# A change to a kernel

A Trainium2 kernel in raw Bass. Each change is traced through the code before it is run; then its result is given, and at the end why.

## The inputs

From the reference program:

~~~python
kernel_name = 'mk_flamingo_gated_d2_seqx_r4_5ebe53'
~~~

The reference program's inputs, by name, type and shape:

~~~text
x: float32 [4, 512, 512]
itok_BxS_13_99985: int32 [4, 512]
ctx_2048: float32 [4, 512, 512]
g_xattn: float32 [2]
g_ffn: float32 [2]
L0_ffn_SU_ug: float32 [512]
L0_ffn_SU_dp: float32 [2048]
L0_ffn_Wscale_ug: float32 [4096]
L0_ffn_Wscale_dp: float32 [512]
L0_ffn_W_up: float32 [2048, 512]
L0_ffn_W_gate: float32 [2048, 512]
L0_ffn_W_down: float32 [512, 2048]
L1_xattn_w: float32 [512]
L1_xattn_u: float32 [512]
L1_ffn_gate_w: float32 [512, 8]
L1_ffn_w1: float32 [8, 512, 448]
L1_ffn_w2: float32 [8, 448, 512]
L1_ffn_w3: float32 [8, 512, 448]
L1_ffn_sw1: float32 [512, 448]
L1_ffn_sw2: float32 [448, 512]
L1_ffn_sw3: float32 [512, 448]
L1_ffn_expert_bias: float32 [8]
~~~

## The kernel

This version passes the check below. Parts that the changes do not touch are left out, as marked.

~~~python
import concourse.bass as bass
from concourse import mybir
from contextlib import ExitStack
ALU = mybir.AluOpType
ACT = mybir.ActivationFunctionType
AX = mybir.AxisListType
F32 = mybir.dt.float32
F32R = mybir.dt.float32r
I32 = mybir.dt.int32
P = 128
D = 512
DC = D // P
TOK = 2048
TT = TOK // P
# ... lines 15 to 36 left out
NT1 = 2 * TT + E1 - 1
# ... lines 38 to 49 left out
C_W = C_H + 3 * P
W_BANKS = (6, 7, 0, 1, 2, 3)
def program(nc, x, tok, ctx, g_xattn, g_ffn, su_ug, su_dp, wscale_ug, wscale_dp, w_up, w_gate, w_down,
            wkv_w, wkv_u, gate_w, w1, w2, w3, sw1, sw2, sw3, expert_bias, consts, out):
    es = ExitStack()
    with es:
# ... lines 56 to 58 left out
        xs1_dram = nc.dram_tensor("xs1_sorted", (NT1 * P, D), F32).ap()
        y1_dram = nc.dram_tensor("y1_all", ((TT + NT1) * P, D), F32).ap()
# ... lines 61 to 71 left out
        cst = keep("cst", [P, C_W])
# ... lines 73 to 108 left out
        W_AT = 3840
# ... lines 110 to 163 left out
        wst1, wst2, row, sel1, mask1, base1, nt1, tend1, tst1, tex1, tex1_i, tend1_i, slf, slw, slr, rsc = run(
# ... lines 165 to 167 left out
            ("slr", [P, 2, TT], I32), ("rsc", [P, 2, TT]))
# ... lines 169 to 176 left out
        fin_low, fin_high = run(W_AT, ("fin_low", [P, TT, D]), ("fin_high", [P, 8, D]))
        ident = cst[:, C_ID:C_ID + P]
        tri = cst[:, C_TRI:C_TRI + P]
        ones = cst[:, C_ONES:C_ONES + P]
# ... lines 181 to 186 left out
        s_zeroed = sem("s_zeroed")
# ... lines 188 to 300 left out
        s_x4 = sem("s_x4")
# ... lines 302 to 336 left out
        def _(sp):
            sp.dma_start(cst[:, 0:C_H], consts[:, 0:C_H]).then_inc(s_cst, 16)
# ... lines 339 to 345 left out
            sp.dma_start(cst[:, C_H:C_W], consts[:, C_H:C_W]).then_inc(s_ch, 16)
# ... lines 347 to 400 left out
            def store(t):
                sp.wait_ge(s_dy, t + 1)
                sp.dma_start(y1_dram[t * P:(t + 1) * P, :], dys[t % 2][:, :]).then_inc(s_dst[t % 2], 16)
# ... lines 404 to 415 left out
            sp.wait_ge(s_zeroed, 16 * 5)
            for t in range(TT + 2, TT + NT1 - 2):
                if t % 2 == 0 and t <= TT + 2 * TT:
                    wait(sp, s_sha, (t - TT - 2) // 2)
                    sp.dma_start(row[:, 0, :], y1_dram[(t - TT - 2) // 2 * P:((t - TT - 2) // 2 + 1) * P, :]).then_inc(s_shl, 16)
                load(t + 2)
                store(t - 2)
            for t in range(TT + NT1 - 4, TT + NT1):
                store(t)
            for t in range(0, TT, 2):
                sp.wait_ge(s_x4, t + 2)
# ... lines 427 to 429 left out
        def _(pool):
            pool.wait_ge(s_cst, 16)
            pool.memset(zero[:, :], 0.0).then_inc(s_zero, 1)
            def inv_std(n, q):
                pool.wait_ge(s_var, NT0 + n + 1)
                pool.tensor_tensor(rstd[:, 4 * q:4 * q + 4], vare[:, 4 * q:4 * q + 4],
                                   cst[:, C_HALF:C_HALF + 4], ALU.pow).then_inc(s_rstd, 1)
# ... lines 437 to 439 left out
            def gather(t):
                wait(pool, s_xn, t - 3)
                pool.indirect_dma_start(xg[:, t % 4, :], None, x_rows,
                                        bass.IndirectOffsetOnAxis(ap=from_i[:, t:t + 1], axis=0)).then_inc(s_xg[t % 4], 16)
# ... lines 444 to 446 left out
            for t in range(NT0):
                pool.wait_ge(s_var, t + 1)
                pool.tensor_tensor(rs0[:, t % 4:t % 4 + 1], va0[:, t % 4:t % 4 + 1], cst[:, C_HALF:C_HALF + 1], ALU.pow).then_inc(s_rstd, 1)
# ... lines 450 to 453 left out
            for q in range(NB):
                for i in range(4 * q, 4 * q + 4):
# ... lines 456 to 459 left out
                    pool.indirect_dma_start(yg[i % 4][:, :], None, y_dram,
                                            bass.IndirectOffsetOnAxis(ap=slot[:, i:i + 1], axis=0))\
                        .then_inc(s_yg[i % 4], 16)
            inv_std(NB - 1, NB - 1)
            def w_part(idx, p):
# ... lines 465 to 467 left out
                return w[bass.ds(idx - 1, 1), :, :].rearrange("e (k p) n -> p (e k) n", p=q)
            places = [0]
            def alone(idx):
                if not isinstance(idx, int) or idx > 2:
                    n = places[0] = places[0] + 1
                    pool.tensor_tensor(pace[:, n:n + 1], pace[:, 0:1], pace[:, 0:1], ALU.add)
# ... lines 474 to 544 left out
            def finish(n):
                pool.wait_ge(s_cn, n + 1)
                pool.tensor_tensor(cnum[:, :], cnum[:, :], cp[:, 0:512], ALU.add).then_inc(s_cna, 1)
                pool.wait_ge(s_cna, n + 1)
                pool.wait_ge(s_cd, n + 1)
                wait(pool, s_cr, n)
                pool.tensor_tensor(c_out(n)[:, :], cnum[:, :], ce[n % 2][:, 2, :], ALU.mult).then_inc(s_cy, 1)
            pool.wait_ge(s_zero, 1)
            values(0)
            for b in range(1, NB):
                inv_std(2 + 2 * b, b - 1)
                offset(2 + 2 * b, b - 1)
                if b == 3:
                    pool.wait_ge(s_gu, 3 * NK)
                    shared_high()
                    shared_raw(0)
                for c in range(DC):
                    n = DC * (b - 1) + c
                    limit(n)
                    values(n + 1)
                    finish(n)
                    if b == 1 and c < 3:
                        pool.dma_start(xs1_dram.rearrange("(q p r) (a d) -> q p (r a) d", p=P, q=3, d=P)[c],
                                       zero[:, :].unsqueeze(1).broadcast_to([P, NT1 // 3 * DC, P])).then_inc(s_zeroed, 16)
                    if b == 2 and c < 2:
                        pool.dma_start(y1_dram[(TT + E1 - 1) * P:, :].rearrange("(q p r) (a d) -> q p (r a) d", p=P, q=2, d=P)[c],
                                       zero[:, :].unsqueeze(1).broadcast_to([P, TT * DC, P])).then_inc(s_zeroed, 16)
                    if b == 3 and c < 3:
                        shared_low(c)
                        if c < 2:
                            shared_raw(c + 1)
                        else:
                            w_raw(1, 0)
                inv_std(3 + 2 * b, b - 1)
                offset(3 + 2 * b, b - 1)
            pool.memset(pace[:, :], 0.0).then_inc(s_zero, 1)
            pool.wait_ge(s_zero, 2)
            pool.wait_ge(s_zeroed, 16 * 5)
            inv_std(10, NB - 1)
            offset(10, NB - 1)
            for n in range(NU - DC, NU):
                limit(n)
                if n + 1 < NU:
                    values(n + 1)
                if n == NU - DC:
                    pool.wait_ge(s_bd, NG)
                    for p in range(3):
                        w_high(1, p, 0)
                finish(n)
                if n == NU - DC:
                    w_low(1, 0, 0)
            pool.wait_ge(s_co, NU)
            for p in range(1, 3):
                w_raw(1, p)
            inv_std(11, NB - 1)
            offset(11, NB - 1)
            for p in range(1, 3):
                w_low(1, p, 0)
            for p in range(3):
                w_raw(2, p)
            pool.wait_ge(s_slot1, 1)
            for t in range(TT):
                for k in range(2):
                    n = 2 * t + k
                    pool.wait_ge(s_row, n + 1)
                    pool.indirect_dma_start(xs1_dram, bass.IndirectOffsetOnAxis(ap=slw[:, k, t:t + 1], axis=0),
                                            rows_at[n % 8], None).then_inc(s_rsc[n % 8], 16)
            w_all(2, 1, TT, TT)
            def w_next(idx, slot, more=True):
                last = pool.value_load(tend1_i[0:1, bass.ds(idx - 3, 1)], min_val=1, max_val=NT1)
                w_all(idx, slot, last + TT, last + TT, more)
            with pool.Fori(3, E1 - 2, 2) as idx:
                w_next(idx, 0)
                w_next(idx + 1, 1)
            w_next(E1 - 1, 0)
            w_next(E1, 1, False)
            last = pool.value_load(tend1_i[0:1, E1 - 2:E1 - 1], min_val=1, max_val=NT1 - 1)
            half = (last + TT + 1) // 2
            for i in range(2):
                pool.wait_ge(s_dst[i], half * 16)
                alone(None)
            for t in range(TT):
                pool.indirect_dma_start(fin_low[:, t, :], None, y1_dram,
                                        bass.IndirectOffsetOnAxis(ap=slr[:, 0, t:t + 1], axis=0)).then_inc(s_yg[t % 4], 16)
            for i in range(2):
                pool.wait_ge(s_dst[i], 16 * ((TT + NT1 + 1 - i) // 2))
            for t in range(TT):
                if t >= 8:
                    pool.wait_ge(s_x4, t - 7)
                pool.indirect_dma_start(fin_high[:, t % 8, :], None, y1_dram,
                                        bass.IndirectOffsetOnAxis(ap=slr[:, 1, t:t + 1], axis=0)).then_inc(s_rsc[t % 8], 16)
        @block.scalar
        def _(act):
            act.dma_start(tok_raw[:, :], tok_v).then_inc(s_tok, 16)
            act.dma_start(gates_raw[:, 0:2], g_xattn.rearrange("(a n) -> a n", a=1).broadcast_to([P, 2])).then_inc(s_gl, 16)
            act.dma_start(gates_raw[:, 2:4], g_ffn.rearrange("(a n) -> a n", a=1).broadcast_to([P, 2])).then_inc(s_gl, 16)
            act.wait_ge(s_gl, 32)
            act.activation(gates[:, :], gates_raw[:, :], ACT.Tanh).then_inc(s_gate, 1)
            for j in range(E0 * DC):
                act.wait_ge(s_wT, j + 1)
                act.activation(wh[:, j, :], bank[W_BANKS[j % 6]][:, :], ACT.Copy).then_inc(s_wh, 1)
            act.dma_start(wrow[:, :], wscale_dp.rearrange("(a n) -> a n", a=1).broadcast_to([P, D])).then_inc(s_wrow, 16)
            def x_high(t):
                act.wait_ge(s_xT, t + 1)
                wait(act, s_up, t - 1)
                act.activation(xh[t % 2][:, :, :].rearrange("p k n -> p (k n)"), bank[0][:, :], ACT.Copy).then_inc(s_xh, 1)
            x_high(0)
            for t in range(NT0 + 2):
                if t + 1 < NT0:
                    x_high(t + 1)
                if t < NT0:
                    act.wait_ge(s_up, t + 1)
                    wait(act, s_mid, t - 1)
                    act.activation(sg[t % 2][:, :], bank[2 + t % 2][:, :], ACT.Silu).then_inc(s_sg, 1)
                if 1 <= t <= NT0:
                    act.wait_ge(s_mT, t)
                    wait(act, s_down, t - 2)
                    act.activation(hh[(t - 1) % 2][:, :, :].rearrange("p k n -> p (k n)"), bank[1][:, :], ACT.Copy).then_inc(s_hh, 1)
                if t >= 2:
                    act.wait_ge(s_down, t - 1)
                    wait(act, s_yst[t % 2], 16 * (t // 2 - 1))
                    act.activation(ysb[t % 2][:, :], bank[4 + t % 2][:, :], ACT.Copy).then_inc(s_y, 1)
                if t == 3:
                    act.wait_ge(s_tabT, 2)
                    act.activation(tab[:, :], bank[6][:, 0:T_ROWS], ACT.Copy).then_inc(s_tabc, 1)
                    act.wait_ge(s_tabc, 1)
                    act.mul(tab[:, T_SUG:T_SDP], tab[:, T_SUG:T_SDP], float(D) ** -0.5).then_inc(s_tabc, 1)
                    act.mul(tab[:, T_SDP:T_WUP], tab[:, T_SDP:T_WUP], float(F0) ** -0.5).then_inc(s_tabc, 1)
                    act.wait_ge(s_wrow, 16)
                    act.mul(wrow[:, :], wrow[:, :], gates[:, 2:3]).then_inc(s_tabc, 1)
                    act.wait_ge(s_ch, 16)
                    act.activation(Hr[:, :], cst[:, C_H:C_H + P], ACT.Copy).then_inc(s_tabc, 1)
            def turn_high(b, c, bk):
                act.wait_ge(s_bT, DC * b + c + 1)
                act.mul(xTh[b % 2][:, c, :], bank[bk][:, :], tab[:, T_SUG + c:T_SUG + c + 1]).then_inc(s_bTh, 1)
            def mixed_high(b, c, bk):
                act.wait_ge(s_hx, DC * b + c + 1)
                act.activation(xTh[b % 2][:, c, :], bank[bk][:, :], ACT.Copy).then_inc(s_hxh, 1)
            def gu_high(j, m, banks):
                for i in range(2):
                    act.wait_ge(s_pa, 4 * j + 2 * m + i + 1)
                    wait(act, s_kept[j % 2], 16 * 3 * (j // 2))
                    act.activation(G[:, j % 2, i, 0, m, :, :], bank[banks[i]][:, :].rearrange("p (n c) -> p c n", c=DC),
                                   ACT.Copy).then_inc(s_ghi, 1)
            def down_high(j):
                for f in range(2):
                    act.wait_ge(s_wdt, 2 * j + f + 1)
                    wait(act, s_kept[j % 2], 16 * 3 * (j // 2))
                    act.activation(DN[:, j % 2, f, 0, :], wdt[:, f, :], ACT.Copy).then_inc(s_wdh, 1)
            def silu(g):
                act.wait_ge(s_gt, g + 1)
                wait(act, s_bhl, g - 1)
                act.activation(bs[g % 2][:, :], bank[0][:, :], ACT.Silu,
                               scale=tab[:, T_WGT + g % NK:T_WGT + g % NK + 1]).then_inc(s_bs, 1)
            def hidden_high(g):
                act.wait_ge(s_bh, g + 1)
                wait(act, s_bd, g - 1)
                act.activation(bhh[g % 2][:, :], bs[g % 2][:, :], ACT.Copy).then_inc(s_bhh, 1)
            def spread(n):
                act.wait_ge(s_cf, n + 1)
                wait(act, s_cd, n - 1)
                act.activation(ce[n % 2][:, 0, :], cd[:, :], ACT.Relu).then_inc(s_cl, 1)
                act.activation(ce[n % 2][:, 1, :], cd[:, :], ACT.Relu, scale=-1.0).then_inc(s_cl, 1)
            def c_norm(n):
                b, c = divmod(n, DC)
                act.wait_ge(s_nmr, 2 * b + 1)
                wait(act, s_ck, n)
                for i in range(4):
                    t = 4 * b + i
                    last = act.activation(xnc[:, i, :], xres[:, t, c * P:(c + 1) * P], ACT.Identity,
                                          bias=nmr[:, t:t + 1], scale=rstd[:, t:t + 1])
                last.then_inc(s_cxn, 1)
            def exps(n):
                e = ce[n % 2]
# ... lines 719 to 845 left out
            for t in range(TT + 2, TT + NT1):
                if t + 1 < TT + NT1:
# ... lines 848 to 851 left out
            T = TT + NT1 - 1
# ... lines 853 to 856 left out
        def _(pe):
# ... lines 858 to 892 left out
            for t in range(NT0 + 2):
                if t + 1 < NT0:
                    x_turn(t + 1)
                if t < NT0:
# ... lines 897 to 900 left out
                    for a, w in ((xl, wh), (xh, wl), (xh, wh)):
                        for k in range(DC):
                            mm = pe.matmul(bank[2 + t % 2][:, :], a[t % 2][:, k, :], w[:, bass.ds(ex * DC + k, 1), :],
# ... lines 904 to 915 left out
                if t >= 2:
# ... lines 917 to 920 left out
                    for a, w in ((hl, wh), (hh, wl), (hh, wh)):
                        for k in range(DC):
                            mm = pe.matmul(bank[4 + t % 2][:, :], a[t % 2][:, k, :], w[:, bass.ds(ey * DC + k, 1), :],
# ... lines 924 to 926 left out
            def prep_a(j, m, banks):
                pe.wait_ge(s_wn[m], 16 * (j + 1))
                for i in range(2):
                    for h in range(4):
                        mm = pe.matmul(bank[banks[i]][:, h * P:(h + 1) * P], wn[m][:, 4 * i + h, :], cst[:, C_H4:C_H4 + P],
                                       start=True, stop=True)
                    mm.then_inc(s_pa, 1)
            def w16(n):
# ... lines 935 to 940 left out
                for i in range(4):
                    mm = pe.matmul(bank[6 + n % 2][:, i * P:(i + 1) * P], wdn_at[n // 2 % 4][:, 4 * (n % 2) + i, :],
                                   cst[:, C_H16:C_H16 + P], start=True, stop=True)
                mm.then_inc(s_w16, 1)
            def prep_w(j, f, bk):
                pe.matmul(bank[bk][:, :], cst[:, C_H:C_H + P], wd16[:, 2 * j + f, :], start=True, stop=True).then_inc(s_pw, 1)
# ... lines 947 to 1103 left out
            def d_up(t, par, shared):
                slot = 1
                if not shared:
                    e = pe.value_load(tex1_i[0:1, bass.ds(t - TT, 1)], min_val=0, max_val=E1 - 1)
# ... lines 1108 to 1115 left out
                for o, at, step, width in ((2, W_1, G_W, G_W if shared and t < HELD else HID), (3, W_3, HID, HID)):
                    n = 0
                    for a, w in ((dxl, Wh), (dxh, Wl), (dxh, Wh)):
                        for k in range(DC):
                            mm = pe.matmul(bank[o][:, 0:width], a[par][:, k, :],
                                           w[:, bass.ds(slot, 1), at + k * step:at + k * step + width].rearrange("p a n -> p (a n)"),
# ... lines 1122 to 1137 left out
            def d_down(t, par, shared):
                slot = 1
                if not shared:
                    e = pe.value_load(tex1_i[0:1, bass.ds(t - TT, 1)], min_val=0, max_val=E1 - 1)
# ... lines 1142 to 1148 left out
                for a, w in ((dhl, Wh), (dhh, Wl), (dhh, Wh)):
                    for k in range(HC):
                        mm = pe.matmul(bank[4][:, :], a[par][:, k, :],
                                       w[0:HP, bass.ds(slot, 1), W_2 + k * D:W_2 + (k + 1) * D].rearrange("p a n -> p (a n)"),
# ... lines 1153 to 1213 left out
            with pe.Fori(TT + 2, TT + NT1 - 2, 2) as t:
# ... lines 1215 to 1219 left out
            T = TT + NT1 - 1
# ... lines 1221 to 1227 left out
        def _(dve):
# ... lines 1229 to 1245 left out
            scan = dve.tensor_tensor_scan(upto[:, :, :].rearrange(flat), reset[:, 0:E0, :].rearrange(flat), mask[:, :, :].rearrange(flat),
                                          0.0, ALU.mult, ALU.add)
# ... lines 1248 to 1254 left out
            chain(dve.tensor_tensor(cmp[:, :, :], base[:, n:n + E0].unsqueeze(2).broadcast_to([P, E0, TT]),
                                    cst[:, C_THR:C_THR + TT].unsqueeze(1).broadcast_to([P, E0, TT]), ALU.is_gt))
            chain(dve.tensor_reduce(ntile[:, :], cmp[:, :, :], AX.X, ALU.add))
            chain(dve.tensor_tensor_scan(tend[:, :], ones[:, 0:E0], ntile[:, :], 0.0, ALU.mult, ALU.add))
            chain(dve.tensor_tensor(tstart[:, :], tend[:, :], ntile[:, :], ALU.subtract))
            chain(dve.tensor_scalar(tstart[:, :], tstart[:, :], float(P), None, ALU.mult))
            chain(dve.tensor_tensor(rank, rank, tstart[:, :].unsqueeze(2).broadcast_to([P, E0, TT]), ALU.add))
            chain(dve.tensor_tensor(rank, rank, mask[:, :, :], ALU.mult))
            chain(dve.tensor_reduce(slot_f[:, :], base[:, 0:n].rearrange("p (e i) -> p i e", i=TT), AX.X, ALU.add))
# ... lines 1264 to 1269 left out
            chain(dve.tensor_tensor(seen[:, :, :], cst[:, C_IOTA:C_IOTA + NT0].unsqueeze(1).broadcast_to(columns),
                                    tile_f[:, :].unsqueeze(2).broadcast_to(columns), ALU.is_equal))
            dve.tensor_tensor(mark[:, :, 0, :], seen[:, :, :], cst[:, C_IOTA:C_IOTA + TT].unsqueeze(2).broadcast_to(columns), ALU.mult)
            chain(dve.tensor_scalar(mark[:, :, 1, :], seen[:, :, :], cst[:, C_LANE:C_LANE + 1], None, ALU.mult))
            dve.sem_inc(s_lane, 1)
            for c in range(4):
                lanes = [P, 4, P]
                dve.tensor_tensor(lane[:, 4 * c:4 * c + 4, :], cst[:, C_IOTA:C_IOTA + P].unsqueeze(1).broadcast_to(lanes),
# ... lines 1278 to 1285 left out
            chain(dve.scalar_tensor_tensor(out=from_f[:, :], in0=bank[4][:, 0:NT0], scalar=float(P), in1=from_f[:, :],
                                           op0=ALU.mult, op1=ALU.add))
            dve.tensor_copy(from_i[:, :], from_f[:, :]).then_inc(s_from, 1)
            chain(dve.tensor_tensor(tcmp[:, :, :], cst[:, C_IOTA:C_IOTA + 48].unsqueeze(2).broadcast_to([P, 48, E0 - 1]),
                                    tend[:, 0:E0 - 1].unsqueeze(1).broadcast_to([P, 48, E0 - 1]), ALU.is_ge))
            chain(dve.tensor_reduce(tex[:, :], tcmp[:, :, :], AX.X, ALU.add))
            dve.tensor_copy(tex_i[:, :], tex[:, :]).then_inc(s_slot, 1)
            def deviations(q, signed=False):
# ... lines 1294 to 1298 left out
                dve.tensor_scalar(vare[:, 4 * q:4 * q + 4], mv[:, 4 * q:4 * q + 4, 1], EPS, None, ALU.add).then_inc(s_var, 1)
# ... lines 1300 to 1304 left out
            def x_stats(t):
# ... lines 1306 to 1308 left out
                dve.tensor_scalar(va0[:, t % 4:t % 4 + 1], mv0[:, t % 4, 1:2], EPS, None, ALU.add).then_inc(s_var, 1)
# ... lines 1310 to 1347 left out
            def residual(q):
                dve.wait_ge(s_x[q], 16)
                for i in range(4 * q, 4 * q + 4):
                    dve.wait_ge(s_yg[i % 4], 16 * (i // 4 + 1))
                    dve.scalar_tensor_tensor(out=xres[:, i, :], in0=yg[i % 4][:, :], scalar=gates[:, 0:1], in1=xres[:, i, :],
                                             op0=ALU.mult, op1=ALU.add).then_inc(s_x1, 1)
# ... lines 1354 to 1394 left out
            def add_batch(b):
                for i in range(4):
# ... lines 1397 to 1400 left out
                    dve.tensor_tensor(xres[:, 4 * b + i, :], bank[2 + i][:, :], xres[:, 4 * b + i, :], ALU.add).then_inc(s_acc, 1)
            def norm(out_ap, in_ap, t, scale):
                return dve.tensor_scalar(out_ap, in_ap, mv[:, t, 0:1], scale, ALU.subtract, ALU.mult)
            def front(n):
                decay = tab[:, T_DEC + n % DC:T_DEC + n % DC + 1]
                dve.wait_ge(s_ck, n + 1)
                chain(dve.tensor_tensor_scan(co[:, 1:513], decay.broadcast_to([P, 512]), bank[6][:, :], LOWEST, ALU.add, ALU.max))
# ... lines 1408 to 1411 left out
            def sums(n):
# ... lines 1413 to 1418 left out
                dve.tensor_tensor_scan(cp[:, 1:513], e[:, 0, :], cev[:, :], 0.0, ALU.mult, ALU.add)
                chain(dve.tensor_tensor_scan(cq[:, 1:513], e[:, 0, :], e[:, 1, :], 0.0, ALU.mult, ALU.add))
                wait(dve, s_cy, n)
                dve.tensor_tensor(cnum[:, :], bank[7][:, :], e[:, 2, :], ALU.mult).then_inc(s_cn, 1)
                chain(dve.tensor_tensor(e[:, 2, :], e[:, 2, :], cq[:, 0:512], ALU.add))
# ... lines 1424 to 1426 left out
            def add_out(n, bk):
# ... lines 1428 to 1430 left out
                dve.scalar_tensor_tensor(out=x_part, in0=bank[bk][:, :].rearrange("p (i c) -> p i c", i=4), scalar=gates[:, 1:2],
                                         in1=x_part, op0=ALU.mult, op1=ALU.add).then_inc(s_co, 1)
# ... lines 1433 to 1446 left out
            for g in range(NG):
# ... lines 1448 to 1477 left out
                if b > 0:
                    if k == 0:
                        if b == 1:
# ... lines 1481 to 1483 left out
                            chain(dve.tensor_tensor(wub[:, :], tab[:, T_DEC:T_BON], tab[:, T_BON:T_ROWS], ALU.add))
                            chain(dve.tensor_scalar(wlim[:, :], wub[:, :], -1.0, BIG, ALU.mult, ALU.add))
# ... lines 1486 to 1514 left out
            def scores():
# ... lines 1516 to 1524 left out
                chain(dve.tensor_reduce(red[:, :], prob[:, :, :], AX.X, ALU.add))
                chain(dve.reciprocal(red[:, :], red[:, :]))
                chain(dve.tensor_tensor(prob[:, :, :], prob[:, :, :], per_token(red[:, :]), ALU.mult))
                chain(dve.tensor_tensor(pb[:, :, :], prob[:, :, :], bias8[:, :].unsqueeze(1).broadcast_to([P, TT, E1]), ALU.add))
# ... lines 1529 to 1531 left out
            def choice():
# ... lines 1533 to 1536 left out
                count = cst[:, C_IOTA:C_IOTA + E1].unsqueeze(1).broadcast_to([P, TT, E1])
# ... lines 1538 to 1540 left out
                dve.tensor_tensor(mask1[:, 0:TT, :], sel[0][:, :, :], sel[1][:, :, :], ALU.add).then_inc(s_mask1, 1)
                for k in range(2):
                    chain(dve.tensor_tensor(tmp8[:, :, :], sel[k][:, :, :], prob[:, :, :], ALU.mult))
                    chain(dve.tensor_reduce(rsc[:, k, :], tmp8[:, :, :], AX.X, ALU.add))
                    chain(dve.tensor_tensor(rsc[:, k, :], rsc[:, k, :], rstd[:, :], ALU.mult))
            def places():
                dve.wait_ge(s_rank1, 1)
                chain(dve.tensor_copy(base1[:, :, :].rearrange("p i e -> p (i e)"), bank[5][:, 0:(TT + 1) * E1]))
                chain(dve.tensor_tensor(cmp1[:, :, :], base1[:, TT, :].unsqueeze(2).broadcast_to([P, E1, TT]),
                                        cst[:, C_THR:C_THR + TT].unsqueeze(1).broadcast_to([P, E1, TT]), ALU.is_gt))
                chain(dve.tensor_reduce(nt1[:, :], cmp1[:, :, :], AX.X, ALU.add))
                chain(dve.tensor_scalar(nt1[:, :], nt1[:, :], 1.0, None, ALU.max))
                chain(dve.tensor_tensor_scan(tend1[:, :], ones[:, 0:E1], nt1[:, :], 0.0, ALU.mult, ALU.add))
                chain(dve.tensor_tensor(tst1[:, :], tend1[:, :], nt1[:, :], ALU.subtract))
                chain(dve.tensor_scalar(tst1[:, :], tst1[:, :], float(P), None, ALU.mult))
                chain(dve.tensor_tensor(base1[:, 0:TT, :], base1[:, 0:TT, :], tst1[:, :].unsqueeze(1).broadcast_to([P, TT, E1]), ALU.add))
                for k in range(2):
                    chain(dve.tensor_tensor(tmp8[:, :, :], base1[:, 0:TT, :], sel[k][:, :, :], ALU.mult))
                    chain(dve.tensor_reduce(slf[:, k, :], tmp8[:, :, :], AX.X, ALU.add))
                chain(dve.tensor_copy(slw[:, :, :], slf[:, :, :]))
                chain(dve.tensor_scalar(slf[:, :, :], slf[:, :, :], float(TOK), None, ALU.add))
                chain(dve.tensor_tensor(slr[:, 0, :], slf[:, 0, :], slf[:, 1, :], ALU.min))
                chain(dve.tensor_tensor(slr[:, 1, :], slf[:, 0, :], slf[:, 1, :], ALU.max))
                chain(dve.tensor_copy(tend1_i[:, :], tend1[:, :]))
                chain(dve.tensor_tensor(tcmp1[:, :, :], cst[:, C_IOTA:C_IOTA + 48].unsqueeze(2).broadcast_to([P, 48, E1 - 1]),
                                        tend1[:, 0:E1 - 1].unsqueeze(1).broadcast_to([P, 48, E1 - 1]), ALU.is_ge))
                chain(dve.tensor_reduce(tex1[:, :], tcmp1[:, :, :], AX.X, ALU.add))
# ... lines 1568 to 1619 left out
            for t in range(TT + 2, TT + NT1):
                if t + 1 < TT + NT1:
# ... lines 1622 to 1624 left out
                if t % 2 == 1 and t <= TT + 2 * TT + 1:
                    i = (t - TT - 3) // 2
                    dve.wait_ge(s_shl, 16 * (i + 1))
                    dve.scalar_tensor_tensor(out=xres[:, i, :], in0=row[:, 0, :], scalar=gates[:, 3:4], in1=xres[:, i, :],
                                             op0=ALU.mult, op1=ALU.add).then_inc(s_sha, 1)
            d_hid(TT + NT1 - 1)
# ... lines 1631 to 1633 left out
            for t in range(TT):
                last = dve.scalar_tensor_tensor(out=xres[:, t, :], in0=fin_low[:, t, :], scalar=gates[:, 3:4],
                                                in1=xres[:, t, :], op0=ALU.mult, op1=ALU.add)
            chain(last)
            for t in range(TT):
                dve.wait_ge(s_rsc[t % 8], 16 * (2 * TT // 8 + t // 8 + 1))
                dve.scalar_tensor_tensor(out=xres[:, t, :], in0=fin_high[:, t % 8, :], scalar=gates[:, 3:4],
                                         in1=xres[:, t, :], op0=ALU.mult, op1=ALU.add).then_inc(s_x4, 1)
# ... lines 1642 to 1681 left out
~~~

## The check

Each version is built for the chip and then run in the instruction-level simulator with its race detector on. The run must end, and the outputs must be finite and agree with the reference within bounds. A version can fail by a data race, a semaphore race, a deadlock, NaN or inf, wrong values, a read of memory that it has not written, or a refusal by the build. The simulator fills memory that was never written with NaN and refuses most reads of bytes that still belong to an earlier tile. The race detector takes semaphore waits and drains, with what follows from them, as order. Queue order serves between TensorE's matmuls and transposes, except in the row-tile case below; on another engine it does not order a compute instruction's write after an earlier compute instruction's read, whatever the distance. It also counts as data races, when nothing orders them, two engines on one PSUM bank and 32-partition quadrant, reads included; two matmuls from different row tiles of one tiling mode into one bank and quadrant; and two Pool instructions in which different Q7 cores both read or both write the same 16 partitions, the cores being counted from each operand's start partition. A wait on an engine's compute instruction covers its earlier compute instructions. Most reads of SBUF or PSUM bytes last written under another tensor's name are refused, padding included.

## Change 1, to the kernel above

~~~diff
--- before.py
+++ after.py
@@ -628,6 +628,8 @@
                                         bass.IndirectOffsetOnAxis(ap=slr[:, 0, t:t + 1], axis=0)).then_inc(s_yg[t % 4], 16)
             for i in range(2):
                 pool.wait_ge(s_dst[i], 16 * ((TT + NT1 + 1 - i) // 2))
+            pool.indirect_dma_start(y1_dram, bass.IndirectOffsetOnAxis(ap=slr[:, 0, 0:1], axis=0), fin_low[:, 0, :], None,
+                                    bounds_check=(TT + NT1) * P - 1, oob_is_err=False, compute_op=ALU.add).then_inc(s_x4, 16)
             for t in range(TT):
                 if t >= 8:
                     pool.wait_ge(s_x4, t - 7)
~~~

### Trace

1. The diff has one hunk, in the Pool program. After the two final `s_dst` waits and before the `fin_high` loop it adds one indirect DMA. The source is `fin_low[:, 0, :]`, shape [128, 512] in SBUF. The destination is `y1_dram`, at rows `slr[:, 0, 0:1]`, with `compute_op=ALU.add`. The bounds limit is `(TT + NT1) * P - 1`, and completion adds 16 to `s_x4`.

2. Operand legality. `y1_dram` has `(TT+NT1)*P` rows of D floats, so the last legal row index equals the stated bound. The source row is D = 512 floats, one destination row per partition. The Trainium skill's DMA page assigns indirect and accumulating DMAs to the GpSimd path, and both sides are fp32, so there is no cast. The offset column is the int32 AP that the `fin_low` gather at t = 0 already uses. Duplicate indices would be a hazard, but the slots come from ranks plus tile starts and are meant to be distinct within the column. No refusal is visible here.

3. Who writes `fin_low[:, 0, :]`? The writer is the t = 0 gather in `pool.indirect_dma_start(fin_low[:, t, :], None, y1_dram, ...)`, which ends with `.then_inc(s_yg[t % 4], 16)`, so on `s_yg[0]`. The trips are t = 0 on `s_yg[0]`, t = 7 on `s_yg[3]` and t = 15 on `s_yg[3]`. Does Pool wait on `s_yg[0]` before the new DMA? The only instructions between are `pool.wait_ge(s_dst[i], 16 * ((TT + NT1 + 1 - i) // 2))` for i = 0 and 1. Those count SP's stores from `dys` into `y1_dram`, and SP's store loop waits on `s_dy`, not on the final gathers. Nothing in them covers a gather's completion.

4. Could the queue itself supply that order? The DMA page says two DMAs on one engine and queue are not ordered for a later read of an earlier write, and only the completion semaphore orders them. The new DMA therefore reads `fin_low[:, 0, :]` while gather 0 may still be writing it. This is an unordered write and read of the same SBUF bytes, and it holds on every schedule because no wait exists.

5. Does the write side in DRAM close? The earlier stores to `y1_dram` are covered by the `s_dst` waits for all TT+NT1 tiles, so the add is ordered after them. The sixteen `fin_low` gathers read `y1_dram`, and gather 0 reads the very rows that the add modifies. None of them is waited for. This is a second unordered pair.

6. After the new DMA, `fin_high` gathers for t = 0..7 issue with no wait at all, since `if t >= 8` guards the only one. They read `y1_dram` through `slr[:, 1, ...]` while the add may be in flight. The rows actually touched should differ, since `slr[:, 0]` and `slr[:, 1]` hold the minimum and maximum of a token's two distinct slots. Whether the detector compares rows or the whole tensor is not printed. The pairs of steps 4 and 5 do not depend on it.

7. Semaphore `s_x4`. In the code before the change DVE adds 1 per tile in the last loop, `.then_inc(s_x4, 1)`, for t = 0..15, reaching 16. Pool waits for `t - 7`, which is 1 at t = 8 and 8 at t = 15. SP waits for `t + 2`, which is 2 first and 16 last. The new DMA supplies 16 of its own. With DVE at 0 its completion alone can meet every one of these waits, SP's 16 included. So Pool may overwrite `fin_high[:, 0, :]` before DVE has read it, and SP may pass its waits early. A wait that two different sources can meet is a semaphore race as well.

8. Which one is met first? The new DMA touches `fin_low` and `y1_dram` when it runs, before its completion increment reaches `s_x4`. The unordered accesses thus precede the confused count. DVE's first `s_x4` increment also needs the `fin_high` gather at t = 0, issued after the new DMA.

9. Values. The add does not change gather 0 if that gather has completed, and later gathers should not name those rows, so wrong values are not the leading failure. No deadlock appears either, because the extra count only loosens waits.

10. Weighing: the missing `s_yg[0]` wait before the read of `fin_low[:, 0, :]`, with the concurrent `y1_dram` gathers, is certain and comes first. The shared `s_x4` is a real second fault. The forecast is a data race report at the new DMA, with a semaphore race on `s_x4` as the alternative.

Verdict before the run: it fails with a data race (chance of passing: 2 in 100).

### Result

The version failed with a data race.

~~~text
RaceCondition: Single-core race (core 0)
READ(fin_low_203) without proper synchronization with prior op WRITE(fin_low_203) that updates s_yg0 to 80, but this READ only waited on s_yg0 >= 64. Both are SDMA packets (numbered per (queue, engine) ring, over the whole run, in the order their producers registered them): prior is packets on SWDGE queue 0 (qPoolDynamic) engines 0,1,2,3,4,5,6,7,8,9,10,11,12,13,14,15 (#144 on engine 0); current is packets on SWDGE queue 0 (qPoolDynamic) engines 0,1,2,3,4,5,6,7,8,9,10,11,12,13,14,15 (#160 on engine 0): same ring (engine 0), but no packet from #144 up to (not including) #160 carries DMB, and a b [cut]
Prior Instruction I-1561 :  PL DMACopy out=[dt.float32@fin_low_203_set:[[8192, 128], [1, 512]]] in=[dt.float32@y1_all_set:[[512, 7040], [1, 512]], dt.int32@slr_189_set:[[32, 128], [1, 1]], R[Pool_last_index_1559]] queue=qPoolDynamic mode=Copy oob_is_err=True cce_op=AluOpType.bypass single_packet=False ant_dge_precooked=False  update:S[s_yg0]+=16
Current Instruction I-1611 :  PL DMACopy out=[dt.float32@y1_all_set:[[512, 7040], [1, 512]]] in=[dt.float32@fin_low_203_set:[[8192, 128], [1, 512]], dt.int32@slr_189_set:[[32, 128], [1, 1]], R[Pool_val_7039_1609]] queue=qPoolDynamic mode=Copy oob_is_err=False cce_op=AluOpType.add single_packet=False ant_dge_precooked=False  update:S[s_x4]+=16
~~~

## Trying a fix

Steps 3 and 4 found this: I-1561 is gather 0, raising `s_yg[0]` from 64 to 80, and I-1611 is the add. The message is cut after the barrier remark. The repair also covers step 5's gathers, step 6's reads and step 7's `s_x4`.

~~~diff
--- before.py
+++ after.py
@@ -629,6 +629,9 @@
             for i in range(2):
                 pool.wait_ge(s_dst[i], 16 * ((TT + NT1 + 1 - i) // 2))
+            for i in range(4):
+                pool.wait_ge(s_yg[i], 16 * (2 * TT // 4))
             pool.indirect_dma_start(y1_dram, bass.IndirectOffsetOnAxis(ap=slr[:, 0, 0:1], axis=0), fin_low[:, 0, :], None,
-                                    bounds_check=(TT + NT1) * P - 1, oob_is_err=False, compute_op=ALU.add).then_inc(s_x4, 16)
+                                    bounds_check=(TT + NT1) * P - 1, oob_is_err=False, compute_op=ALU.add).then_inc(s_zeroed, 16)
+            pool.wait_ge(s_zeroed, 16 * 6)
             for t in range(TT):
                 if t >= 8:
~~~

Each `s_yg` semaphore ends at 128, four residual gathers and four final ones, so all `fin_low` gathers land before the add. The sixth `s_zeroed` increment follows the five that the waits for 80 count, and the wait for 96 keeps the `fin_high` gathers behind the add. `s_x4` is DVE's alone again. The remaining risk is an unseen use of these semaphores or rows in left-out lines, which looks small. Chance of passing: 88 in 100.

The patched version passed the check.

The run confirms the waits on `s_yg` and `s_zeroed` and the count off `s_x4` together, none tested alone; the patched version was not run on a chip. It cures the fault and keeps the add, but with more order than needed if the slots are distinct: only gather 0 touches those rows and that slice, so by the code `s_yg[0]` at 128 would do. That smaller wait was not run, and it would not satisfy the check if the check compares `y1_dram` as a whole. The overlap with the other gathers and with `fin_high` is given up.

## Why change 1 failed

The deciding rule is on the Trainium skill's DMA page: two DMAs on one engine or queue are not ordered for a read of an earlier write; the page has the issuing engine wait on the first DMA's completion semaphore before it issues the dependent DMA. Before the change Pool did not read `fin_low` back; its reader is DVE, in `in0=fin_low[:, t, :]`, likely behind waits in left-out lines.

For the extra increment on `s_zeroed`, the rule is that an increment which a wait did not count is safe when it is ordered after the increments that the wait counted.

On a chip the add could take stale bytes from `fin_low`, and its count on `s_x4` could let Pool and SP pass their waits early, so harm is possible; not run.

The trace in hindsight. The forecast was right, and steps 3 and 4 decided it. Step 3 calls the `s_dst` waits the only instructions between gather 0 and the add; the gathers for t = 1 to 15 also stand there, but they bring no wait. The `y1_dram` conflict of step 5 and the `s_x4` race of step 7 are not named by the message and were not run alone. The `s_x4` race is likely: the add's increment is ordered neither after the waits that do not count it nor after DVE's increments. The last sentence of step 7 is too broad, since an increment that is ordered after either of these makes no semaphore race. Step 5 and step 10 are too sure of the `y1_dram` pair. Within one ring a later write follows an earlier read, and nothing orders them across engines, so for gather 0 it depends on whether both DMAs put a row on the same engine, which is not printed.

The patched version leaves neither open: it waits for all the gathers and signals `s_zeroed`. Step 6's doubt about how rows of `y1_dram` are compared stays open, since the patch orders the add before the `fin_high` gathers. Step 2's distinct slots were partly inferred, since rank lines are left out.

To carry over. When an added DMA reads a buffer that an earlier DMA filled, even on the same queue, look for a wait, ordered before the added DMA, on the earlier DMA's semaphore at a count that cannot be reached until that DMA has landed. Where a wait on the new completion's semaphore does not count the new increment, check also that the increment is ordered after that wait or after the increments that the wait counts.
